# A change to a kernel

A Trainium2 kernel in raw Bass. Each change is traced through the code before it is run; then its result is given, and at the end why.

## The inputs

From the reference program:

~~~python
kernel_name = 'mk_macaron_d1_jaxref_r4_378d84'
~~~

The reference program's inputs, by name, type and shape:

~~~text
L0_attn_x: float32 [4, 1024, 256]
L0_attn_log_dt: float32 [256]
L0_attn_log_A_real: float32 [256, 32]
L0_attn_A_imag: float32 [256, 32]
L0_attn_C_real: float32 [256, 32]
L0_attn_C_imag: float32 [256, 32]
L0_attn_W: float32 [256, 256]
L0_attn_b: float32 [256]
L0_ffn_w1_w: float32 [1024, 256]
L0_ffn_w1_s: float32 [1024]
L0_ffn_w2_w: float32 [1024, 256]
L0_ffn_w2_s: float32 [1024]
L0_ffn_h1_w: float32 [1024, 1024]
L0_ffn_h1_s: float32 [1024]
L0_ffn_h2_w: float32 [1024, 1024]
L0_ffn_h2_s: float32 [1024]
L0_ffn_w3_w: float32 [256, 1024]
L0_ffn_w3_s: float32 [256]
~~~

## The kernel

This version passes the check below. Parts that the changes do not touch are left out, as marked.

~~~python
from contextlib import ExitStack
import concourse.bass as bass
import numpy as np
from concourse import mybir
ALU = mybir.AluOpType
ACT = mybir.ActivationFunctionType
F32 = mybir.dt.float32
F32R = mybir.dt.float32r
I32 = mybir.dt.int32
AX_X = mybir.AxisListType.X
P = 128
B, L, D, N2, HID = 4, 1024, 256, 32, 1024
HALF, QUART = L // 2, L // 4
TILES = 2 * B
J = HALF // P
JQ = QUART // P
KD = D // P
KH = HID // P
NQ = 2 * J
ORDER = list(range(2 * JQ, NQ)) + list(range(2 * JQ))
EPS = 1e-5
MAGIC = 1.5 * 2.0 ** 23
TWO_PI_DOWN = float(np.nextafter(np.float32(2 * np.pi), np.float32(0)))
INV_TWO_PI = float(1 / (2 * np.pi))
LOG2E, LN2_HI, LN2_LO = 1.4426950408889634, 0.693359375, -2.12194440e-4
A8 = L // P
PAIRS = P // TILES
CH = 4
SUBS = PAIRS // CH
DBL = 7
SEEDS = DBL + 3
EXPS = SEEDS // 2
KPAR = 2 * A8 + 1 + DBL
CHUNK = 1024
STAGES = 5
WEIGHTS = (2 * KD + 2 * KH) * HID + KH * D
N_CHUNKS = WEIGHTS // CHUNK
H1_COL = 2 * KD * HID
PER_U = 3 * KH
ACT_SLOTS = 3
def frequencies():
    h = np.arange(QUART)
    mirrored = np.concatenate([h, HALF - 1 - h])
    return h, mirrored, np.concatenate([4 * h, 4 * h + 2, 2 * mirrored + 1])
def shape_constants():
# ... lines 46 to 68 left out
C_C, C_S, C_NCI, C_CD, C_SD = 0, NQ, 2 * NQ, 3 * NQ, 3 * NQ + 1
C_PH = 3 * NQ + 2
C_MRE, C_MIM = C_PH + 1, C_PH + 3
N_SMALL = C_PH + 5
def seed_at(k):
    return k // 2 + EXPS * (k % 2)
def u_bank(k):
    return 2 * (k % 2) if k < KH else k % 4
def build(nc, a, out):
    ctx = ExitStack()
    with ctx:
        def sem(name):
            return ctx.enter_context(nc.semaphore(name))
        def scratch(name, shape):
            return nc.dram_tensor(name, shape, F32, kind="Internal").ap()
        x1_d, x2_d = scratch("x1_d", (TILES * HALF, D)), scratch("x2_d", (TILES * HALF, D))
        p_d, m_d = scratch("p_d", (B * HALF, D)), scratch("m_d", (B * HALF, D))
        w_d = scratch("w_d", (P, WEIGHTS))
        kpar_d = scratch("kpar_d", (P, P * KPAR))
        kt_d = scratch("kt_d", (P, P * 2 * A8))
        arena_bytes = (nc.sbuf_usable_end - nc.sbuf_base - 64) // 32 * 32
        arena = ctx.enter_context(nc.sbuf_tensor("arena", [P, arena_bytes // 4], F32))
        base = (nc.sbuf_base - arena_bytes + 31) // 32 * 32
        size = lambda shape: 4 * int(np.prod(shape[1:]))
        def zone(start, *tensors):
            made = []
            for name, shape, *dt in tensors:
                made.append(nc.alloc_sbuf_tensor_at(name, shape, dt[0] if dt else F32, offset=base + start))
                start += (size(shape) + 31) // 32 * 32
            assert start <= arena_bytes - 32, (start, arena_bytes)
            return (*made, start)
        w1, w2, h1, h2, w3, W0 = zone(
            0, ("w1", [P, KD, HID], F32R), ("w2", [P, KD, HID], F32R), ("h1", [P, KH, HID], F32R),
            ("h2", [P, KH, HID], F32R), ("w3", [P, KH, D], F32R))
        places = [t[:, :, :].rearrange("p k n -> p (k n)") for t in (w1, w2, h1, h2, w3)]
        scales, s3, ident, small, wmax, flag, expo, stats, mv, vare, rstd, count, X0 = zone(
            W0, ("scales", [P, 4, KH]), ("s3", [P, D]), ("ident", [P, P]),
            ("small", [P, N_SMALL]), ("wmax", [P, 2]), ("flag", [P, 1], I32), ("expo", [P, J]),
            ("stats", [P, J, 6]), ("mv", [P, J, 2]), ("vare", [P, J]), ("rstd", [P, J]), ("count", [P, 1]))
        pm, odd, _ = zone(4 * H1_COL, ("pm", [P, 2, J, 2, D]), ("odd", [P, 2 * J, HALF]))
        assert _ == 4 * (H1_COL + KH * HID)
        xin, z, zhi, zlo, H0 = zone(X0, ("xin", [P, 2, J, D]), ("z", [P, J, D]), ("zhi", [P, KD, HALF], F32R),
                                    ("zlo", [P, KD, HALF], F32R))
        fold, _ = zone(X0, ("fold", [P, 4, JQ, 2, D]))
        hid00, hid01, hid10, hid11, A0 = zone(H0, *((f"hid{i}{p}", [P, KH, HALF], F32R)
                                                    for i in (0, 1) for p in ("hi", "lo")))
        hid = ((hid00, hid01), (hid10, hid11))
        act_o, gated, z2, K0 = zone(
            A0, ("act_o", [P, ACT_SLOTS, HALF]), ("gated", [P, 2, HALF]), ("z2", [P, 2, J, D]))
        ph, dec, table, kpar, kto, taps, _ = zone(
            K0, ("ph", [P, 2, CH, P]), ("dec", [P, CH, P]), ("table", [P, 2, CH, P]), ("kpar", [P, PAIRS, KPAR]),
            ("kto", [P, PAIRS * 2 * A8]), ("taps", [P, P]))
        par, tmp, ea, ek, er, et, tap8, kp, taps8, _ = zone(
            H0, ("par", [P, 5, P]), ("tmp", [P, 24, P]), ("ea", [P, SEEDS, P]), ("ek", [P, EXPS, P]),
            ("er", [P, EXPS, P]), ("et", [P, EXPS, P]), ("tap8", [P, 4, P, A8]), ("kp", [P, P, KPAR]),
            ("taps8", [P, A8]))
        assert _ <= A0
        low, stage, _ = zone(A0, ("low", [P, CHUNK], I32), ("stage", [P, STAGES, CHUNK]))
        quarter, yc, ys, ktab, wt, bias, T0 = zone(
            H0, ("quarter", [P, 6 * JQ, QUART]), ("yc", [P, NQ, 2, D]), ("ys", [P, NQ, 2, D]),
            ("ktab", [P, 2 * NQ + 1, D]), ("wt", [P, KD, D]), ("bias", [P, D]))
        sab, ga, PROD0 = zone(T0, ("sab", [P, 4, QUART]), ("ga", [P, 2, KD, HALF]))
        prod, XC0 = zone(PROD0, ("prod", [P, 4, 2, D]))
        xc, _ = zone(XC0, ("xc", [P, 2, J, D]))
        ef = prod[:, 0:2].rearrange("p i b d -> p i (b d)")
        yab = prod[:, 2:4].rearrange("p i b d -> p i (b d)")
        kpm, krot, _ = zone(T0, ("kpm", [P, 2, J, D]), ("krot", [P, 3, D]))
        assert _ <= PROD0
        kt, flip, _ = zone(XC0, ("kt", [P, P, 2, A8]), ("flip", [P, P]))
        assert XC0 >= K0
        kf2, _ = zone(XC0, ("kf2", [P, 4, JQ, D]))
        ps = ctx.enter_context(nc.psum_tensor("ps", [P, 8, 512], F32))
        s_small = sem("s_small")
# ... lines 142 to 149 left out
        s_step = sem("s_step")
        s_s3 = sem("s_s3")
        s_turns = sem("s_turns")
        s_pstep = sem("s_pstep")
# ... lines 154 to 164 left out
        s_one = sem("s_one")
        s_kpar = sem("s_kpar")
        s_phase = sem("s_phase")
        s_dbl = sem("s_dbl")
# ... lines 169 to 172 left out
        s_tap = sem("s_tap")
        s_kto = sem("s_kto")
        s_ktst = sem("s_ktst")
        s_xin = [sem("s_xin0"), sem("s_xin1")]
        s_bn = sem("s_bn")
        s_mv = sem("s_mv")
        s_stat = sem("s_stat")
        s_rstd = sem("s_rstd")
        s_z = sem("s_z")
        s_zt = sem("s_zt")
        s_zhi = sem("s_zhi")
        s_zlo = sem("s_zlo")
        s_u = sem("s_u")
        s_act = sem("s_act")
        s_gate = sem("s_gate")
        s_ghi = sem("s_ghi")
        s_hi = sem("s_hi")
        s_split = sem("s_split")
        s_o = sem("s_o")
        s_upd = sem("s_upd")
        s_x = sem("s_x")
        s_xst = sem("s_xst")
        s_stat2 = sem("s_stat2")
        s_rstd2 = sem("s_rstd2")
        s_z2 = sem("s_z2")
        s_fold = sem("s_fold")
        s_pm = sem("s_pm")
        s_pmst = sem("s_pmst")
        s_pml = [sem("s_pml0"), sem("s_pml1")]
        s_odd, s_kt, s_quart, s_wt = (sem(n) for n in ("s_odd", "s_kt", "s_quart", "s_wt"))
        s_fold2 = sem("s_fold2")
        s_flip = sem("s_flip")
        s_kpm = sem("s_kpm")
        s_kf2 = sem("s_kf2")
        s_kf = sem("s_kf")
        s_krot = sem("s_krot")
        s_xf = sem("s_xf")
# ... lines 210 to 225 left out
        block = ctx.enter_context(nc.Block())
        def bank(i, n=1):
            return ps[:, i:i + n, :].rearrange("p a b -> p (a b)")
        def rows(dram, first):
            return dram[bass.ds(first, HALF), :].rearrange("(j p) d -> p j d", p=P)
        def chunk(c):
            return slice(c * CHUNK, (c + 1) * CHUNK)
        def place(c):
            at = c * CHUNK
            for flat in places:
                n = flat.shape[1]
                if at < n:
                    return flat[:, at:at + CHUNK]
                at -= n
        H1 = slice(H1_COL, H1_COL + KH * HID)
        h1_words = h1[:, :, :].rearrange("p k n -> p (k n)").bitcast(F32)
        def load_folded(e, hh):
            for i, src in enumerate((m_d, p_d)):
                for b in range(2):
                    e.dma_start(pm[:, 1 - i, :, b, :], rows(src, (2 * hh + b) * HALF)).then_inc(s_pml[hh], 16)
        @block.sync
        def _(sp):
            sp.dma_start(par[:, :, :], a["s4d"]).then_inc(s_par, 16)
            sp.dma_start(taps8[:, :], a["taps8"]).then_inc(s_par, 16)
            sp.dma_start(small[:, :], a["small"]).then_inc(s_par, 16)
            sp.dma_start(xin[:, 0], rows(a["x"], 0)).then_inc(s_xin[0], 16)
            for c in range(N_CHUNKS):
                if c >= STAGES:
# ... lines 254 to 256 left out
                if c == 0:
                    sp.dma_start(ident[:, :], a["ident"]).then_inc(s_small, 16)
                    sp.dma_start(scales[:, :, :], a["scales"]).then_inc(s_small, 16)
                    sp.dma_start(s3[:, :], a["w3_s"]).then_inc(s_small, 16)
            sp.wait_ge(s_kp, 1)
            sp.wait_ge(s_seeds, 1)
# ... lines 263 to 274 left out
            sp.dma_start(w_d[:, H1], a["weights"][:, H1]).then_inc(s_h1d, 16)
            sp.sem_inc(s_xst, 16)
            def store_folded(first):
                sp.dma_start(rows(p_d, first), z2[:, 0]).then_inc(s_pmst, 16)
                sp.dma_start(rows(m_d, first), z2[:, 1]).then_inc(s_pmst, 16)
            def ff_moves(phase, src, dst):
                with sp.Fori(0, B) as b:
                    for g in range(2):
                        T = sp.snap(b * 2 + (phase * TILES + g))
                        here = sp.snap(b * (2 * HALF) + g * HALF)
                        after = sp.snap((b * (2 * HALF) + (g + 1) * HALF) % (TILES * HALF))
                        last_batch = sp.snap((b + (B - 1)) % B * HALF)
                        stored = sp.snap(T * 16 + 16)
                        normed = sp.snap(T + 1)
                        updated = sp.snap(T + 2)
                        folded = sp.snap(b + 1)
                        if phase == 0:
                            slice_ = sp.snap((b * 2 + g) * (PAIRS * KPAR))
                            slice_o = sp.snap((b * 2 + g) * (PAIRS * 2 * A8))
                            sp.wait_ge(s_kto, normed)
                            sp.dma_start(kpar[:, :, :].rearrange("p i n -> p (i n)"),
                                         kpar_d[:, bass.ds(slice_, PAIRS * KPAR)]).then_inc(s_kpar, 16)
                            sp.wait_ge(s_z2, normed)
                        sp.wait_ge(s_xst, stored)
                        sp.dma_start(xin[:, 1 - g], rows(src, after)).then_inc(s_xin[1 - g], 16)
                        if phase == 0 and g == 0:
                            sp.wait_ge(s_pm, folded)
                            store_folded(last_batch)
                        if phase == 0:
                            sp.wait_ge(s_kto, updated)
                            sp.dma_start(kt_d[:, bass.ds(slice_o, PAIRS * 2 * A8)], kto[:, :]).then_inc(s_ktst, 16)
                        sp.wait_ge(s_x, updated)
                        sp.dma_start(rows(dst, here), xin[:, g]).then_inc(s_xst, 16)
            sp.wait_ge(s_kpst, 16)
            ff_moves(0, a["x"], x1_d)
            sp.wait_ge(s_o, TILES)
            sp.dma_start(quarter[:, :, :], a["quarter"]).then_inc(s_quart, 16)
            sp.dma_start(wt[:, :, :], a["proj"]).then_inc(s_wt, 16)
            sp.dma_start(bias[:, :], a["bias"]).then_inc(s_wt, 16)
            sp.wait_ge(s_pmst, 32 * B + 32)
            sp.wait_ge(s_pm, B + 1)
            store_folded((B - 1) * HALF)
            sp.wait_ge(s_pmst, 32 * B + 64)
            sp.wait_ge(s_xst, 16 * TILES + 16)
            for n in range(B):
                if n == 0:
                    sp.wait_ge(s_xf, J)
                    sp.wait_ge(s_fold2, 1)
                    load_folded(sp, 1)
                    sp.wait_ge(s_krot, NQ)
                else:
                    sp.wait_ge(s_xcst, 32 * n)
                for g in range(2):
                    sp.dma_start(xc[:, g], rows(x1_d, (2 * n + g) * HALF)).then_inc(s_xcl, 16)
                if n == B - 2:
                    sp.wait_ge(s_xf, 2 * NQ)
                    sp.dma_start(xin[:, 0], rows(x2_d, 0)).then_inc(s_xin[0], 16)
                sp.wait_ge(s_xc, n + 1)
                for g in range(2):
                    sp.dma_start(rows(x2_d, (2 * n + g) * HALF), xc[:, g]).then_inc(s_xcst, 16)
            sp.wait_ge(s_uv, 2 * B)
            sp.dma_start(h1_words, w_d[:, H1]).then_inc(s_h1, 16)
            sp.wait_ge(s_xcst, 32 * B)
            ff_moves(1, x2_d, out)
            sp.wait_ge(s_xst, 16 * 2 * TILES + 16)
            sp.wait_ge(s_xin[0], 32 * (B + 1))
            sp.wait_ge(s_h1, 16)
        turns = kp[:, :, 2 * A8]
        coefficients = ((tmp[:, 22], tmp[:, 23]), (tmp[:, 2], tmp[:, 3]))
        @block.gpsimd
        def _(pool):
            nc.gpsimd.memset(expo[:, :], -0.5).then_inc(s_one, 1)
            pool.wait_ge(s_one, 1)
            def inverse_root(wait, value, done):
                pool.wait_ge(wait, value)
                nc.gpsimd.tensor_tensor(rstd[:, :], vare[:, :], expo[:, :], ALU.pow).then_inc(done, 1)
            inverse_root(s_stat, 1, s_rstd)
            G = nc.gpsimd
            steps = [0]
            def step(ins):
                ins.then_inc(s_pstep, 1)
                steps[0] += 1
                pool.wait_ge(s_pstep, steps[0])
            lift8 = lambda x: x.unsqueeze(2).to_broadcast([P, P, A8])
            pool.wait_ge(s_turns, 1)
            step(G.tensor_tensor(tap8[:, 3], lift8(turns), taps8[:, :].unsqueeze(1).to_broadcast([P, P, A8]), ALU.mult))
            for i, quarter_ in enumerate((0.25, 0.0)):
                step(G.tensor_scalar(tap8[:, 2], tap8[:, 3], quarter_, MAGIC, ALU.add, ALU.add))
                step(G.tensor_scalar(tap8[:, 2], tap8[:, 2], MAGIC, quarter_, ALU.subtract, ALU.subtract))
                step(G.tensor_tensor(tap8[:, i], tap8[:, 3], tap8[:, 2], ALU.subtract))
            pool.sem_inc(s_arg8, 1)
            growth = tap8[:, 2]
            pool.wait_ge(s_seeds, 1)
            step(G.memset(growth[:, :, 0:1], 1.0))
            for k in range(3):
                n = 1 << k
                step(G.tensor_tensor(growth[:, :, n:2 * n], growth[:, :, 0:n],
                                     ea[:, seed_at(DBL + k)].unsqueeze(2).to_broadcast([P, P, n]), ALU.mult))
            pool.wait_ge(s_fun, 8)
            lre, lim = tap8[:, 3], tap8[:, 0]
            step(G.tensor_tensor(lre, tap8[:, 0], growth, ALU.mult))
            step(G.tensor_tensor(lim, tap8[:, 1], growth, ALU.mult))
            pool.wait_ge(s_coef, 1)
            for i, (x1_, x2_) in enumerate(coefficients):
                step(G.tensor_tensor(tap8[:, 1], lift8(x1_), lre, ALU.mult))
                step(G.tensor_tensor(tap8[:, 2], lift8(x2_), lim, ALU.mult))
                step(G.tensor_tensor(kp[:, :, i * A8:(i + 1) * A8], tap8[:, 1], tap8[:, 2], ALU.add))
            pool.sem_inc(s_kp, 1)
            pool.wait_ge(s_wmax, 1)
            nc.gpsimd.partition_all_reduce(wmax[:, 1:2], wmax[:, 0:1], P, bass.bass_isa.ReduceOp.max).then_inc(s_wall, 1)
            pool.wait_ge(s_wcopy, N_CHUNKS)
            nc.gpsimd.memset(dec[:, :, :], 1.0).then_inc(s_one, 1)
            pool.wait_ge(s_one, 2)
            pool.wait_ge(s_taps0, 16)
            def raw_step(t, c):
                mine = slice(c * CH, (c + 1) * CH)
                pool.wait_ge(s_table, t * SUBS + (c + 1))
                nc.gpsimd.tensor_tensor(ph[:, c % 2], kpar[:, mine, 2 * A8:2 * A8 + 1].to_broadcast([P, CH, P]),
                                        taps[:, :].unsqueeze(1).to_broadcast([P, CH, P]), ALU.mult).then_inc(s_phase, 1)
                pool.wait_ge(s_table, t * SUBS + (c + 2))
                for k in range(DBL):
                    n = 1 << k
                    seed = kpar[:, mine, 2 * A8 + 1 + k:2 * A8 + 2 + k].to_broadcast([P, CH, n])
                    nc.gpsimd.tensor_tensor(dec[:, :, n:2 * n], dec[:, :, 0:n], seed, ALU.mult).then_inc(s_dbl, 1)
                    pool.wait_ge(s_dbl, t * (SUBS * DBL) + (c * DBL + k + 1))
            def ff_norms(phase):
                with pool.Fori(0, B) as b:
                    for g in range(2):
                        t = b * 2 + g
                        if phase == 0:
                            inverse_root(s_stat2, t + 1, s_rstd2)
                            pool.wait_ge(s_kpar, t * 16 + 16)
                            for c in range(SUBS):
                                raw_step(t, c)
                        inverse_root(s_stat, t + (2 + phase * (TILES + 1)), s_rstd)
            ff_norms(0)
            pool.wait_ge(s_u, (TILES - 1) * PER_U + 2 * KH)
            pool.wait_ge(s_h1d, 16)
            nc.gpsimd.dma_start(odd[:, :, :], a["odd"]).then_inc(s_odd, 16)
            pool.wait_ge(s_pmst, 32 * B + 32)
            load_folded(nc.gpsimd, 0)
            pool.wait_ge(s_ktst, 16 * TILES + 16)
            nc.gpsimd.dma_start(kt[:, :, :, :].rearrange("p i j a -> p (i j a)"), kt_d).then_inc(s_kt, 16)
            nc.gpsimd.dma_start(flip[:, :], a["flip"]).then_inc(s_kt, 16)
            inverse_root(s_stat2, TILES + 1, s_rstd2)
            for n in range(2 * NQ):
                q = ORDER[n % NQ]
                pool.wait_ge(s_prc, n + 1)
                nc.gpsimd.tensor_tensor(yc[:, q], prod[:, 0], prod[:, 1], ALU.add).then_inc(s_yc, 1)
                pool.wait_ge(s_prs, n + 1)
                nc.gpsimd.tensor_tensor(ys[:, q], prod[:, 2], prod[:, 3], ALU.subtract).then_inc(s_ys, 1)
            inverse_root(s_stat, TILES + 2, s_rstd)
            ff_norms(1)
        @block.scalar
        def _(act):
            A = nc.scalar.activation
            placed = [0]
            def place_weights(n):
                for c in range(placed[0], placed[0] + n):
                    act.wait_ge(s_stage[c % STAGES], 16 * (c // STAGES + 1))
                    A(place(c), stage[:, c % STAGES, :], ACT.Copy).then_inc(s_wcopy, 1)
                placed[0] += n
            act.wait_ge(s_arg, 1)
            A(et[:, 0:2], er[:, 0:2], ACT.Tanh, scale=0.5).then_inc(s_fun, 1)
            place_weights(2)
            act.wait_ge(s_arg, 2)
            A(et[:, 0:EXPS], er[:, 0:EXPS], ACT.Tanh, scale=0.5).then_inc(s_fun, 1)
            place_weights(2)
            act.wait_ge(s_arg, 3)
            A(tmp[:, 5], tmp[:, 9], ACT.Tanh, scale=0.5).then_inc(s_fun, 1)
            for i in (2, 3, 4):
                A(tmp[:, 4 + i], tmp[:, i], ACT.Sin, scale=TWO_PI_DOWN).then_inc(s_fun, 1)
            place_weights(2)
            act.wait_ge(s_arg8, 1)
            for i in (0, 1):
                A(tap8[:, i], tap8[:, i], ACT.Sin, scale=TWO_PI_DOWN).then_inc(s_fun, 1)
            place_weights(N_CHUNKS - placed[0])
            act.sem_inc(s_act, PER_U)
            def hidden(T, k, func, scale):
                act.wait_ge(s_u, T * PER_U + (k + 1))
                act.wait_ge(s_split, (T + 1) * PER_U + (k + 1 - ACT_SLOTS))
                A(act_o[:, k % ACT_SLOTS], bank(u_bank(k)), func, scale=scale).then_inc(s_act, 1)
            def gated_high(T, m):
                act.wait_ge(s_gate, (T + 1) * KH + (m + 1))
                A(hid[0][0][:, m], gated[:, m % 2], ACT.Copy).then_inc(s_ghi, 1)
            def z_high(value):
                act.wait_ge(s_zt, value)
                A(zhi[:, :, :].rearrange("p k n -> p (k n)"), bank(6, 2), ACT.Copy).then_inc(s_zhi, 1)
            def ff_activations(phase):
                with act.Fori(0, B) as b:
                    for g in range(2):
                        T = b * 2 + (phase * TILES + g)
                        for m in range(KH):
                            hidden(T, m, ACT.Silu, scales[:, 0, m:m + 1])
                            if m:
                                gated_high(T, m - 1)
                        gated_high(T, KH - 1)
                        for layer in (1, 2):
                            for m in range(KH):
                                hidden(T, layer * KH + m, ACT.Gelu, scales[:, 1 + layer, m:m + 1])
                                if phase == 0 and layer == 1 and m % 2 == 0:
                                    c = m // 2
                                    act.wait_ge(s_red, T * SUBS + (c + 1))
                                    A(ph[:, c % 2], ph[:, c % 2], ACT.Sin, scale=TWO_PI_DOWN).then_inc(s_sin, 1)
                        z_high(b * 2 + (g + 2 + phase * (TILES + 1)))
            z_high(1)
            ff_activations(0)
            for X in range(2 * B):
                act.wait_ge(s_ab, X + 1)
                if X:
                    act.wait_ge(s_ef, X)
                else:
                    act.wait_ge(s_krot, NQ)
                A(sab[:, :, :].rearrange("p i n -> p (i n)"), bank(0, 2), ACT.Copy).then_inc(s_sab, 1)
                act.wait_ge(s_yab, X + 1)
                if X >= 2 and X % 2 == 0:
                    act.wait_ge(s_pj, X // 2)
                A(ga[:, :, X % 2], yab, ACT.Gelu).then_inc(s_g, 1)
            z_high(TILES + 2)
            ff_activations(1)
        @block.vector
        def _(dve):
            V = nc.vector
            steps = [0]
            def step(ins):
                ins.then_inc(s_step, 1)
                steps[0] += 1
                dve.wait_ge(s_step, steps[0])
            def col(i):
                return small[:, i:i + 1]
            def reduce_turns(out_, x, r, quarter_):
                step(V.tensor_scalar(r, x, quarter_, MAGIC, ALU.add, ALU.add))
                step(V.tensor_scalar(r, r, MAGIC, quarter_, ALU.subtract, ALU.subtract))
                return V.tensor_tensor(out_, x, r, ALU.subtract)
            def exp_reduce(x, n):
                k_, r_ = ek[:, 0:n], er[:, 0:n]
                step(V.tensor_scalar(k_, x, LOG2E, 127.0, ALU.mult, ALU.add))
                step(V.tensor_scalar(k_, k_, 254.0, 0.0, ALU.min, ALU.max))
                step(V.tensor_scalar(k_, k_, MAGIC, -MAGIC - 127.0, ALU.add, ALU.add))
                step(V.scalar_tensor_tensor(et[:, 0:n], k_, -LN2_HI, x, ALU.mult, ALU.add))
                step(V.scalar_tensor_tensor(r_, k_, -LN2_LO, et[:, 0:n], ALU.mult, ALU.add))
                step(V.tensor_scalar(k_, k_, MAGIC + 127.0, None, ALU.add))
                return V.tensor_scalar(k_.bitcast(I32), k_.bitcast(I32), 23, None, ALU.logical_shift_left)
            def exp_finish(out_, n):
                h, r_ = et[:, 0:n], er[:, 0:n]
                step(V.tensor_scalar(r_, h, -1.0, 1.0, ALU.mult, ALU.add))
                step(V.reciprocal(r_, r_))
                step(V.scalar_tensor_tensor(r_, h, 1.0, r_, ALU.add, ALU.mult))
                return V.tensor_tensor(out_, r_, ek[:, 0:n], ALU.mult)
            checked = [0]
            def check_weights(n):
                for _ in range(n):
                    c = checked[0]
                    dve.wait_ge(s_stage[c % STAGES], 16 * (c // STAGES + 1))
                    bits = stage[:, c % STAGES, :].bitcast(I32)
                    if c == 0:
                        V.tensor_copy(low[:, :], bits).then_inc(s_wbits, 1)
                    else:
                        dve.wait_ge(s_wbits, c)
                        V.tensor_tensor(low[:, :], low[:, :], bits, ALU.bitwise_or).then_inc(s_wbits, 1)
                    checked[0] += 1
            def norm(x, z_, stat, root, root_v, done, calls):
                for j in range(J):
                    last = V.bn_stats(stats[:, j], x[:, j])
                last.then_inc(s_bn, 1)
                dve.wait_ge(s_bn, calls + 1)
                V.memset(count[:, :], 0.0)
                for j in range(J):
                    last = V.bn_aggr(mv[:, j], stats[:, j])
                last.then_inc(s_mv, 1)
                dve.wait_ge(s_mv, calls + 1)
                V.tensor_scalar(vare[:, :], mv[:, :, 1], EPS, None, ALU.add).then_inc(stat, 1)
                dve.wait_ge(root, root_v)
                for j in range(J):
                    last = V.tensor_scalar(z_[:, j], x[:, j], mv[:, j, 0:1], rstd[:, j:j + 1], ALU.subtract, ALU.mult)
                last.then_inc(done, 1)
# ... lines 551 to 553 left out
            dve.wait_ge(s_xin[0], 16)
            norm(xin[:, 0], z, s_stat, s_rstd, 1, s_z, 0)
            dve.wait_ge(s_fun, 1)
            step(exp_finish(tmp[:, 0:2], 2))
# ... lines 558 to 591 left out
            def cross(out_, x0, y0, x1, y1, op):
                V.tensor_tensor(q1, x0, y0, ALU.mult)
                step(V.tensor_tensor(q2, x1, y1, ALU.mult))
                step(V.tensor_tensor(out_, q1, q2, op))
# ... lines 596 to 608 left out
            dve.wait_ge(s_small, 48)
            V.tensor_scalar(s3[:, :], s3[:, :], 0.5, None, ALU.mult).then_inc(s_s3, 1)
            check_weights(N_CHUNKS - checked[0])
            dve.wait_ge(s_wbits, N_CHUNKS)
            step(V.tensor_scalar(low[:, :], low[:, :], 0xFFF, None, ALU.bitwise_and))
            V.tensor_reduce(wmax[:, 0:1], low[:, :], AX_X, ALU.max).then_inc(s_wmax, 1)
            def split(T, k, src, hi, lo):
                V.tensor_copy(hi, src).then_inc(s_hi, 1)
                dve.wait_ge(s_hi, T * (2 * KH) + (k - KH + 1))
                V.tensor_tensor(lo, src, hi.bitcast(F32), ALU.subtract).then_inc(s_split, 1)
            def z_low(value):
                dve.wait_ge(s_zhi, value)
                V.tensor_tensor(zlo[:, :, :].rearrange("p k n -> p (k n)"), bank(6, 2),
                                zhi[:, :, :].rearrange("p k n -> p (k n)").bitcast(F32), ALU.subtract).then_inc(s_zlo, 1)
            z_low(1)
            dve.wait_ge(s_wall, 1)
            V.tensor_copy(flag[:, :], wmax[:, 1:2]).then_inc(s_flag, 1)
            dve.sem_inc(s_split, PER_U)
            dve.sem_inc(s_gate, KH)
            for s_ in (s_x, s_kto):
                dve.sem_inc(s_, 1)
            dve.sem_inc(s_table, 2)
            dve.wait_ge(s_kpst, 16)
            dve.wait_ge(s_s3, 1)
            def turn_step(t, c):
                p_, r_ = ph[:, c % 2], table[:, c % 2]
                dve.wait_ge(s_phase, t * SUBS + (c + 1))
                dve.wait_ge(s_tap, t * SUBS + (c + 1))
                V.tensor_scalar(r_, p_, col(C_PH), MAGIC, ALU.add, ALU.add).then_inc(s_rnd, 1)
                dve.wait_ge(s_rnd, t * (2 * SUBS) + (2 * c + 1))
                V.tensor_scalar(r_, r_, MAGIC, col(C_PH), ALU.subtract, ALU.subtract).then_inc(s_rnd, 1)
                dve.wait_ge(s_rnd, t * (2 * SUBS) + (2 * c + 2))
                V.tensor_tensor(p_, p_, r_, ALU.subtract).then_inc(s_red, 1)
            def table_step(t, c):
                dve.wait_ge(s_sin, t * SUBS + (c + 1))
                dve.wait_ge(s_dbl, t * (SUBS * DBL) + (c + 1) * DBL)
                V.tensor_tensor(table[:, c % 2], ph[:, c % 2], dec[:, :, :], ALU.mult).then_inc(s_table, 1)
            upd = gated[:, :, :].rearrange("p a n -> p (a n)").rearrange("p (j d) -> p j d", j=J)
            def second_norm(g, t):
                norm(xin[:, g], z2[:, g], s_stat2, s_rstd2, t + 1, s_z2, t * 2 + 1)
            def first_fold(b):
                dve.wait_ge(s_z2, b * 2 + 1)
                V.tensor_tensor(upd, z2[:, 0], z2[:, 1], ALU.add).then_inc(s_fold, 1)
                dve.wait_ge(s_fold, b * 2 + 1)
                V.tensor_tensor(z2[:, 1], z2[:, 0], z2[:, 1], ALU.subtract).then_inc(s_fold, 1)
                dve.wait_ge(s_fold, b * 2 + 2)
                V.tensor_copy(z2[:, 0], upd).then_inc(s_pm, 1)
            def ff_vector(phase):
                prep = phase * (TILES + 1)
                norms = phase * (2 * TILES + 2)
                per = 2 if phase == 0 else 1
                with dve.Fori(0, B) as b:
                    for g in range(2):
                        T = b * 2 + (phase * TILES + g)
                        t = b * 2 + g
                        dve.wait_ge(s_x, T + 1)
                        if phase == 0 and g == 1:
                            dve.wait_ge(s_pm, b + 1)
                        for m in range(KH + 1):
                            if m < KH:
                                dve.wait_ge(s_u, T * PER_U + (m + 1))
                                dve.wait_ge(s_act, (T + 1) * PER_U + (m + 1))
                                dve.wait_ge(s_split, (T + 1) * PER_U + (m - 1 if m > 1 else 0))
                                V.scalar_tensor_tensor(gated[:, m % 2], bank(u_bank(m) + 1), scales[:, 1, m:m + 1],
                                                       act_o[:, m % ACT_SLOTS], ALU.mult, ALU.mult).then_inc(s_gate, 1)
                            if m:
                                dve.wait_ge(s_ghi, T * KH + m)
                                V.tensor_tensor(hid[0][1][:, m - 1], gated[:, (m - 1) % 2],
                                                hid[0][0][:, m - 1].bitcast(F32), ALU.subtract).then_inc(s_split, 1)
                        if phase == 0:
                            dve.wait_ge(s_pmst, b * 32 + (32 + 32 * g))
                            second_norm(1 - g, t)
                            if g == 0:
                                first_fold(b)
                        for layer in (1, 2):
                            for m in range(KH):
                                k = layer * KH + m
                                dve.wait_ge(s_act, (T + 1) * PER_U + (k + 1))
                                split(T, k, act_o[:, k % ACT_SLOTS], hid[layer % 2][0][:, m], hid[layer % 2][1][:, m])
                                if phase == 0 and layer == 1:
                                    (turn_step, table_step)[m % 2](t, m // 2)
                            if phase == 0 and layer == 1:
                                dve.wait_ge(s_tap, t * SUBS + (SUBS + 2))
                                dve.wait_ge(s_ktst, t * 16 + 16)
                                V.tensor_copy(kto[:, :], ps[:, 6, 0:PAIRS * 2 * A8]).then_inc(s_kto, 1)
                            if layer == 1:
                                dve.wait_ge(s_xin[1 - g], (b + (phase * (B + g) + g + 1)) * 16)
                                norm(xin[:, 1 - g], z, s_stat, s_rstd, t + (prep + 2), s_z, t * per + (norms + per))
                        z_low(t + (prep + 2))
                        dve.wait_ge(s_o, T + 1)
                        V.tensor_tensor(upd, bank(4, 2).rearrange("p (j d) -> p j d", j=J),
                                        s3[:, :].unsqueeze(1).to_broadcast([P, J, D]), ALU.mult).then_inc(s_upd, 1)
                        dve.wait_ge(s_upd, T + 1)
                        V.tensor_tensor(xin[:, g], xin[:, g], upd, ALU.add).then_inc(s_x, 1)
            dve.sem_inc(s_pmst, 32)
            dve.sem_inc(s_ktst, 16)
            step(V.memset(z2[:, 0], 0.0))
            step(V.memset(xin[:, 1], 0.0))
            ff_vector(0)
            dve.wait_ge(s_pmst, 32 * B + 32)
            dve.wait_ge(s_x, TILES + 1)
            second_norm(1, TILES)
            first_fold(B)
            def second_fold(hh):
                dve.wait_ge(s_pml[hh], 64)
                if hh == 0:
                    dve.wait_ge(s_xst, 16 * TILES + 16)
                else:
                    dve.wait_ge(s_xf, NQ)
                for i in range(2):
                    near, far = pm[:, i, 0:JQ], pm[:, i, JQ:J]
                    V.tensor_tensor(fold[:, 2 * i], near, far, ALU.add)
                    last = V.tensor_tensor(fold[:, 2 * i + 1], near, far, ALU.subtract)
                last.then_inc(s_fold2, 1)
# ... lines 723 to 752 left out
            def products(hh, i):
                n, q = hh * NQ + i, ORDER[i]
                xc_, xs_ = (ps[:, 2 * (i % 3) + p].rearrange("p (b d) -> p b d", b=2) for p in (0, 1))
                spread = lambda s_: ktab[:, s_].unsqueeze(1).to_broadcast([P, 2, D])
                kre, kim, kre2 = spread(q), spread(NQ + q), spread(q if q else 2 * NQ)
                dve.wait_ge(s_xf, n + 1)
# ... lines 759 to 761 left out
                else:
                    dve.wait_ge(s_yc, n)
                if i == 0 and hh:
                    dve.wait_ge(s_g, 4 * hh)
                V.tensor_tensor(prod[:, 0], xc_, kre, ALU.mult)
# ... lines 767 to 775 left out
            def sums(X):
# ... lines 777 to 787 left out
                u_ = 2 + 2 * (X % 2)
                V.tensor_tensor(ef[:, 0], ef[:, 0], bank(u_), ALU.add)
                V.tensor_tensor(ef[:, 1], ef[:, 1], bank(u_ + 1), ALU.add).then_inc(s_usum, 1)
                dve.wait_ge(s_usum, X + 1)
                if X:
# ... lines 793 to 795 left out
            def update(n):
                dve.wait_ge(s_xcl, 32 * (n + 1))
                for g in range(2):
                    last = V.tensor_tensor(xc[:, g], xc[:, g], bias[:, :].unsqueeze(1).to_broadcast([P, J, D]), ALU.add)
                last.then_inc(s_xb, 1)
                dve.wait_ge(s_xb, n + 1)
                dve.wait_ge(s_pj, n + 1)
                for g in range(2):
                    last = V.tensor_tensor(xc[:, g], xc[:, g], bank(project_bank(n, g), 2)
                                           .rearrange("p (j d) -> p j d", j=J), ALU.add)
                last.then_inc(s_xc, 1)
            dve.wait_ge(s_wt, 32)
            for hh in range(2):
# ... lines 809 to 814 left out
                else:
                    dve.wait_ge(s_xin[0], 16 * (B + 2))
                    norm(xin[:, 0], z, s_stat, s_rstd, TILES + 2, s_z, 2 * TILES + 2)
                update(2 * hh)
                sums(4 * hh + 3)
# ... lines 820 to 824 left out
        def _(pe):
            MM = nc.tensor.matmul
            def transpose_z(value):
                pe.wait_ge(s_z, value)
                for k in range(KD):
                    for j in range(J):
                        last = nc.tensor.transpose(ps[:, 6 + k, j * P:(j + 1) * P], z[:, j, k * P:(k + 1) * P],
                                                   ident[:, :])
                last.then_inc(s_zt, 1)
            pe.sem_inc(s_tap, 2)
            pe.wait_ge(s_small, 48)
            transpose_z(1)
# ... lines 837 to 839 left out
            def product(o, weight, cols, act_, n, dt, after=None):
                for k in range(n):
                    if after:
                        after(k)
                    for i, part in enumerate(act_):
                        last = MM(o, weight[:, k, cols].bitcast(dt), part[:, k].bitcast(dt),
                                  start=(k == 0 and i == 0), stop=(k == n - 1 and i == 1))
                return last
            def tap_step(t, c):
                pe.wait_ge(s_table, t * SUBS + (c + 3))
                for i in range(c * CH, (c + 1) * CH):
                    last = MM(ps[:, 6, i * 2 * A8:(i + 1) * 2 * A8], table[:, c % 2, i % CH, :], kpar[:, i, 0:2 * A8],
                              start=True, stop=True)
                last.then_inc(s_tap, 1)
            def ff_tensor(phase, dt):
                prep = phase * (TILES + 1)
                with pe.Fori(0, B) as b:
                    for g in range(2):
                        T = b * 2 + (phase * TILES + g)
# ... lines 859 to 861 left out
                        for m in range(KH):
# ... lines 863 to 867 left out
                            cols = slice(m * P, (m + 1) * P)
                            product(bank(u_bank(m)), w1, cols, (zhi, zlo), KD, dt)
                            product(bank(u_bank(m) + 1), w2, cols, (zhi, zlo), KD, dt).then_inc(s_u, 1)
                        for layer, weight in ((1, h1), (2, h2)):
                            for m in range(KH):
                                k = layer * KH + m
                                if layer == 1 and m < 4:
                                    if m % 2 == 0:
                                        pe.wait_ge(s_act, (T + 1) * PER_U + (KH - 1 + m // 2))
                                    else:
                                        pe.wait_ge(s_gate, (T + 1) * KH + (KH - 1 + m // 2))
                                else:
                                    pe.wait_ge(s_act, (T + 1) * PER_U + (k - 3))
                                if layer == 1 and m == 0 and phase == 1:
                                    pe.wait_ge(s_h1, 16)
                                ready = (lambda kk: pe.wait_ge(s_split, (T + 1) * PER_U + ((layer - 1) * KH + kk + 1)))
                                product(bank(u_bank(k)), weight, slice(m * P, (m + 1) * P), hid[(layer - 1) % 2], KH, dt,
                                        ready if m == 0 else None).then_inc(s_u, 1)
                                if phase == 0:
                                    if layer == 1 and m in (3, 5, 7):
                                        tap_step(t, (m - 3) // 2)
                                    if layer == 2 and m == 1:
                                        tap_step(t, 3)
                        if phase == 0:
                            pe.wait_ge(s_kto, t + 2)
                        transpose_z(t + (prep + 2))
                        for j in range(J):
                            o = ps[:, 4 + j // 2, (j % 2) * D:(j % 2 + 1) * D]
                            for k in range(KH):
                                if j == 0:
                                    pe.wait_ge(s_split, (T + 1) * PER_U + (2 * KH + k + 1))
                                for i in range(2):
                                    last = MM(o, hid[0][i][:, k, j * P:(j + 1) * P].bitcast(dt), w3[:, k].bitcast(dt),
                                              start=(k == 0 and i == 0), stop=(k == KH - 1 and i == 1))
                        last.then_inc(s_o, 1)
            def feed_forward(phase):
                with pe.If(long_weights != 0):
                    pe.wait_ge(s_raw, 16 * 5)
                    ff_tensor(phase, F32)
                with pe.Else():
                    ff_tensor(phase, F32R)
            feed_forward(0)
            CEE, SEE, CEO, SEO, CEE_T, SEE_T = (i * JQ for i in range(6))
            COS, SIN = 0, J
# ... lines 912 to 925 left out
            def forward(hh, i):
# ... lines 927 to 936 left out
                elif i == 2:
                    pe.wait_ge(s_x, TILES + 1)
                else:
                    pe.wait_ge(s_act, (TILES + 1) * PER_U)
                flat = lambda x: x.rearrange("p b d -> p (b d)")
                spectrum(i, [bank(2 * (i % 3) + p) for p in (0, 1)], lambda w, k: flat(pm[:, w, k]),
                         lambda w, k: flat(fold[:, w, k])).then_inc(s_xf, 1)
            def mirror_taps():
                pe.wait_ge(s_kt, 32)
                pe.wait_ge(s_zlo, TILES + 1)
                for n, i in enumerate((2, 3, 6, 7)):
                    last = MM(ps[:, 6 + n // 2, (n % 2) * D:(n % 2 + 1) * D], flip[:, :],
                              kt[:, :, :, i].rearrange("p i j -> p j i"), start=True, stop=True)
                last.then_inc(s_flip, 1)
            def taps_spectrum():
                pe.wait_ge(s_kpm, 1)
                for n in range(NQ):
                    if n == J:
                        pe.wait_ge(s_kf2, 1)
                        pe.wait_ge(s_quart, 16)
                    if n >= 2:
                        pe.wait_ge(s_krot, n - 1)
                    spectrum(n, [ps[:, 6 + n % 2, p * D:(p + 1) * D] for p in (0, 1)], lambda w, k: kpm[:, w, k],
                             lambda w, k: kf2[:, w, k]).then_inc(s_kf, 1)
            def inverse(X):
                hh, x = X // 4, X % 4
                b2, ch = x // 2, slice((x % 2) * P, (x % 2 + 1) * P)
                def part(o, src, blocks_, tab):
                    for n, q in enumerate(blocks_):
                        last = MM(o, src[:, q, b2, ch], tab(n), start=(n == 0), stop=(n == len(blocks_) - 1))
                    return last
# ... lines 968 to 980 left out
                u_ = 2 + 2 * (x % 2)
                part(bank(u_), ys, range(2 * JQ, NQ), lambda n: odd[:, SIN + n])
                part(bank(u_ + 1), yc, range(2 * JQ, NQ), lambda n: odd[:, COS + n]).then_inc(s_uv, 1)
            def project(n):
                pe.wait_ge(s_g, 2 * n + 2)
                if n == 0:
                    pe.wait_ge(s_krot, NQ)
                else:
                    pe.wait_ge(s_xc, n)
                for g in range(2):
                    for j in range(J):
                        o = ps[:, project_bank(n, g) + j // 2, (j % 2) * D:(j % 2 + 1) * D]
                        for k in range(KD):
                            last = MM(o, ga[:, g, k, j * P:(j + 1) * P], wt[:, k], start=(k == 0), stop=(k == KD - 1))
                last.then_inc(s_pj, 1)
# ... lines 996 to 1019 left out
def project_bank(n, g):
    return 4 if g else 2 if n == B - 1 else 6
NAMES = {"x": (TILES * HALF, D), "weights": (P, WEIGHTS), "scales": (P, 4, KH), "w3_s": (P, D),
         "s4d": (P, 5, P), "proj": (P, KD, D), "bias": (P, D), "quarter": (P, 6 * JQ, QUART), "odd": (P, 2 * J, HALF),
         "small": (P, N_SMALL), "taps": (P, P), "taps8": (P, A8), "ident": (P, P), "flip": (P, P)}
def blocks(m):
    return m.reshape(-1, P, m.shape[-1]).transpose(1, 0, 2)
def kernel(**inputs):
# ... lines 1028 to 1032 left out
    n_ = np.arange(QUART)
    order = np.concatenate([n_, HALF - 1 - n_, L - 1 - n_, HALF + n_])
    lay = {"x": s("x")[:, order].reshape(TILES * HALF, D)}
    lay["weights"] = np.concatenate([blocks(f(n).T).reshape(P, -1) for n in ("w1_w", "w2_w", "h1_w", "h2_w", "w3_w")], 1)
    lay["scales"] = np.stack([f(n).reshape(KH, P).T for n in ("w1_s", "w2_s", "h1_s", "h2_s")], 1)
# ... lines 1038 to 1047 left out
    for name, shape in NAMES.items():
        arrays[f"in_{name}"] = np.ascontiguousarray(lay[name]).reshape(shape)
        a[name] = nc.dram_tensor(f"in_{name}", shape, F32, kind="ExternalInput").ap()
    out = nc.dram_tensor("out_x", (TILES * HALF, D), F32, kind="ExternalOutput").ap()
# ... lines 1052 to 1058 left out
~~~

## The check

Each version is built for the chip and then run in the instruction-level simulator with its race detector on. The run must end, and the outputs must be finite and agree with the reference within bounds. A version can fail by a data race, a semaphore race, a deadlock, NaN or inf, wrong values, a read of memory that it has not written, or a refusal by the build. The simulator fills memory that was never written with NaN and refuses most reads of bytes that still belong to an earlier tile. The race detector takes semaphore waits and drains, with what follows from them, as order. Queue order serves between TensorE's matmuls and transposes, except in the row-tile case below; on another engine it does not order a compute instruction's write after an earlier compute instruction's read, whatever the distance. It also counts as data races, when nothing orders them, two engines on one PSUM bank and 32-partition quadrant, reads included; two matmuls from different row tiles of one tiling mode into one bank and quadrant; and two Pool instructions in which different Q7 cores both read or both write the same 16 partitions, the cores being counted from each operand's start partition. A wait on an engine's compute instruction covers its earlier compute instructions. Most reads of SBUF or PSUM bytes last written under another tensor's name are refused, padding included.

## Change 1, to the kernel above

~~~diff
--- before.py
+++ after.py
@@ -115,6 +115,7 @@
         hid = ((hid00, hid01), (hid10, hid11))
         act_o, gated, z2, K0 = zone(
             A0, ("act_o", [P, ACT_SLOTS, HALF]), ("gated", [P, 2, HALF]), ("z2", [P, 2, J, D]))
+        output, _ = zone(H0 + 2 * size([P, KH, HALF]), ("output", [P, J * D]))
         ph, dec, table, kpar, kto, taps, _ = zone(
             K0, ("ph", [P, 2, CH, P]), ("dec", [P, CH, P]), ("table", [P, 2, CH, P]), ("kpar", [P, PAIRS, KPAR]),
             ("kto", [P, PAIRS * 2 * A8]), ("taps", [P, P]))
@@ -189,6 +190,7 @@
         s_hi = sem("s_hi")
         s_split = sem("s_split")
         s_o = sem("s_o")
+        s_ocopy = sem("s_ocopy")
         s_upd = sem("s_upd")
         s_x = sem("s_x")
         s_xst = sem("s_xst")
@@ -307,7 +309,7 @@
                         sp.dma_start(rows(dst, here), xin[:, g]).then_inc(s_xst, 16)
             sp.wait_ge(s_kpst, 16)
             ff_moves(0, a["x"], x1_d)
-            sp.wait_ge(s_o, TILES)
+            sp.wait_ge(s_x, TILES + 1)
             sp.dma_start(quarter[:, :, :], a["quarter"]).then_inc(s_quart, 16)
             sp.dma_start(wt[:, :, :], a["proj"]).then_inc(s_wt, 16)
             sp.dma_start(bias[:, :], a["bias"]).then_inc(s_wt, 16)
@@ -339,6 +341,7 @@
             sp.wait_ge(s_xst, 16 * 2 * TILES + 16)
             sp.wait_ge(s_xin[0], 32 * (B + 1))
             sp.wait_ge(s_h1, 16)
+        halfout = output[:, :].rearrange("p (j d) -> p j d", j=J)
         turns = kp[:, :, 2 * A8]
         coefficients = ((tmp[:, 22], tmp[:, 23]), (tmp[:, 2], tmp[:, 3]))
         @block.gpsimd
@@ -397,17 +400,26 @@
                     seed = kpar[:, mine, 2 * A8 + 1 + k:2 * A8 + 2 + k].to_broadcast([P, CH, n])
                     nc.gpsimd.tensor_tensor(dec[:, :, n:2 * n], dec[:, :, 0:n], seed, ALU.mult).then_inc(s_dbl, 1)
                     pool.wait_ge(s_dbl, t * (SUBS * DBL) + (c * DBL + k + 1))
-            def ff_norms(phase):
+            def ff_pool(phase):
                 with pool.Fori(0, B) as b:
                     for g in range(2):
                         t = b * 2 + g
+                        T = b * 2 + (phase * TILES + g)
                         if phase == 0:
+                            pool.wait_ge(s_kpar, t * 16 + 16)
+                            raw_step(t, 0)
                             inverse_root(s_stat2, t + 1, s_rstd2)
-                            pool.wait_ge(s_kpar, t * 16 + 16)
-                            for c in range(SUBS):
+                            for c in range(1, SUBS):
                                 raw_step(t, c)
                         inverse_root(s_stat, t + (2 + phase * (TILES + 1)), s_rstd)
-            ff_norms(0)
+                        pool.wait_ge(s_ocopy, T + 1)
+                        nc.gpsimd.tensor_tensor(halfout, halfout, s3[:, :].unsqueeze(1).to_broadcast([P, J, D]),
+                                                ALU.mult).then_inc(s_upd, 1)
+                        pool.wait_ge(s_upd, T + 1)
+                        nc.gpsimd.tensor_tensor(xin[:, g], xin[:, g], halfout, ALU.add).then_inc(s_x, 1)
+            pool.wait_ge(s_s3, 1)
+            pool.sem_inc(s_x, 1)
+            ff_pool(0)
             pool.wait_ge(s_u, (TILES - 1) * PER_U + 2 * KH)
             pool.wait_ge(s_h1d, 16)
             nc.gpsimd.dma_start(odd[:, :, :], a["odd"]).then_inc(s_odd, 16)
@@ -424,7 +436,7 @@
                 pool.wait_ge(s_prs, n + 1)
                 nc.gpsimd.tensor_tensor(ys[:, q], prod[:, 2], prod[:, 3], ALU.subtract).then_inc(s_ys, 1)
             inverse_root(s_stat, TILES + 2, s_rstd)
-            ff_norms(1)
+            ff_pool(1)
         @block.scalar
         def _(act):
             A = nc.scalar.activation
@@ -477,6 +489,8 @@
                                     act.wait_ge(s_red, T * SUBS + (c + 1))
                                     A(ph[:, c % 2], ph[:, c % 2], ACT.Sin, scale=TWO_PI_DOWN).then_inc(s_sin, 1)
                         z_high(b * 2 + (g + 2 + phase * (TILES + 1)))
+                        act.wait_ge(s_o, T + 1)
+                        A(output[:, :], bank(4, 2), ACT.Copy).then_inc(s_ocopy, 1)
             z_high(1)
             ff_activations(0)
             for X in range(2 * B):
@@ -625,11 +639,9 @@
             V.tensor_copy(flag[:, :], wmax[:, 1:2]).then_inc(s_flag, 1)
             dve.sem_inc(s_split, PER_U)
             dve.sem_inc(s_gate, KH)
-            for s_ in (s_x, s_kto):
-                dve.sem_inc(s_, 1)
+            dve.sem_inc(s_kto, 1)
             dve.sem_inc(s_table, 2)
             dve.wait_ge(s_kpst, 16)
-            dve.wait_ge(s_s3, 1)
             def turn_step(t, c):
                 p_, r_ = ph[:, c % 2], table[:, c % 2]
                 dve.wait_ge(s_phase, t * SUBS + (c + 1))
@@ -661,7 +673,6 @@
                     for g in range(2):
                         T = b * 2 + (phase * TILES + g)
                         t = b * 2 + g
-                        dve.wait_ge(s_x, T + 1)
                         if phase == 0 and g == 1:
                             dve.wait_ge(s_pm, b + 1)
                         for m in range(KH + 1):
@@ -675,6 +686,7 @@
                                 dve.wait_ge(s_ghi, T * KH + m)
                                 V.tensor_tensor(hid[0][1][:, m - 1], gated[:, (m - 1) % 2],
                                                 hid[0][0][:, m - 1].bitcast(F32), ALU.subtract).then_inc(s_split, 1)
+                        dve.wait_ge(s_x, T + 1)
                         if phase == 0:
                             dve.wait_ge(s_pmst, b * 32 + (32 + 32 * g))
                             second_norm(1 - g, t)
@@ -695,11 +707,6 @@
                                 dve.wait_ge(s_xin[1 - g], (b + (phase * (B + g) + g + 1)) * 16)
                                 norm(xin[:, 1 - g], z, s_stat, s_rstd, t + (prep + 2), s_z, t * per + (norms + per))
                         z_low(t + (prep + 2))
-                        dve.wait_ge(s_o, T + 1)
-                        V.tensor_tensor(upd, bank(4, 2).rearrange("p (j d) -> p j d", j=J),
-                                        s3[:, :].unsqueeze(1).to_broadcast([P, J, D]), ALU.mult).then_inc(s_upd, 1)
-                        dve.wait_ge(s_upd, T + 1)
-                        V.tensor_tensor(xin[:, g], xin[:, g], upd, ALU.add).then_inc(s_x, 1)
             dve.sem_inc(s_pmst, 32)
             dve.sem_inc(s_ktst, 16)
             step(V.memset(z2[:, 0], 0.0))
@@ -884,7 +891,7 @@
                                 product(bank(u_bank(k)), weight, slice(m * P, (m + 1) * P), hid[(layer - 1) % 2], KH, dt,
                                         ready if m == 0 else None).then_inc(s_u, 1)
                                 if phase == 0:
-                                    if layer == 1 and m in (3, 5, 7):
+                                    if layer == 1 and m in (4, 6, 7):
                                         tap_step(t, (m - 3) // 2)
                                     if layer == 2 and m == 1:
                                         tap_step(t, 3)
~~~

### Trace

1. The diff, hunk by hunk.
 - `zone(H0 + 2 * size([P, KH, HALF]), ("output", [P, J * D]))`: new F32 buffer of 4096 bytes.
 - `s_ocopy`: new semaphore.
 - sync: the `quarter`/`wt`/`bias` loads wait on `s_x` instead of `s_o`.
 - `halfout`: a [P,4,256] view of `output`.
 - Pool: `raw_step(t, 0)` goes ahead of the `s_stat2` root. Pool now scales `halfout` and adds it into `xin[:, g]`, with `s_upd`, `s_x`, a wait on `s_s3` and the seed of `s_x`.
 - ACT: copies banks 4-5 to `output` after `z_high`.
 - DVE: loses the `s_x` seed, the `s_s3` wait and the update block with its `s_o` and `s_upd` waits. Its `s_x` wait moves behind the gate loop.
 - PE: taps 0..2 are issued after m = 4, 6, 7.

2. Where does `output` lie? `size([P,8,512])` = 16384, so it starts at H0+32768, the start of `hid10`, and covers `hid10[:, 0:2]`. ACT writes it after `act.wait_ge(s_o, T + 1)`. PE reads `hid10` in layer 2, before the w3 products whose last one increments `s_o`; that wait covers them. DVE writes `hid10` in layer 1 and reads it back in the `lo` subtract. PE's `ready` waits see all eight of those `s_split` increments, so they also precede `s_o`.

3. Can the next `hid10` write run over Pool's reads? At T=0, DVE needs `s_x` ≥ 1, the seed. At T=1 it needs 2, which is the xin add of tile 0, the last reader of `halfout`. At T=15 it needs 16. The wait stands before layer 1, whose split makes the first `hid10` write. DVE rewrites all eight slices, so PE reads no bytes named `output`. The next ACT write of `output` follows that tile's splits through PE's `s_o`. Closed.

4. Prep and the middle phase use the same bytes. `par`/`tmp` and the rest precede tile 0's layer 1 as before. `quarter` ends at 12288, `yc` at 28672, `ys` at 45056, so `output` meets `ys[2]` and `ys[3]`. Pool's `ys` write waits on `s_prs` from DVE, which has passed `dve.wait_ge(s_x, TILES + 1)`. That orders even Pool's own earlier read. The DMAs wait for `s_x` ≥ 9.

5. Removed DVE wait on `s_o`: the gate loop of T+1 writes `hid[0][1]`, and PE's w3 products of T read it. Are these still ordered? DVE first does `dve.wait_ge(s_ghi, T * KH + m)`. For T=1, m=1 this needs 9, an ACT increment behind ACT's wait on `s_o` ≥ 1. ACT's own `hid[0][0]` writes lie behind that same wait. Both are ordered after the products.

6. `gated` no longer holds the update; `upd` remains in `first_fold`. DVE's last gate subtract reads `gated[:, 1]`, then `first_fold` writes over it. Between them stand `dve.wait_ge(s_bn, ...)` and `s_z2` in `second_norm`, and a wait on later DVE instructions covers earlier ones. ACT's reads are covered by `s_ghi`. The g=1 loop waits on `s_pm` ≥ b+1 before rewriting `gated`. For the next g=0, the prior tile's splits are all required by `(T+1)*PER_U`.

7. Banks 4-5: only ACT reads them now. PE rewrites them at the end of T+1, behind `s_split` increments that DVE makes after `s_x` ≥ T+2, hence after `s_ocopy`. The other products use banks 0..3, since `u_bank(m)+1` is at most 3. Forward block i=2 waits on `s_x` ≥ 9. The copy reads banks 4-5 while DVE's `z_low` reads 6-7, so there is no conflict.

8. `xin`: does Pool see the DMA's bytes without waiting on `s_xin`? DVE waited and normed them, `s_z` reached PE's transposes, and `s_o` and `s_ocopy` follow. DVE's last reads of that slot are covered by the same `s_z`. Store DMAs wait on `s_x` ≥ T+2. The reload of `xin[1-g]` waits on `s_xst` ≥ 16T+16 and, in phase 0, on `s_z2` ≥ T+1, so `second_norm` has read it. The norm for T+1 reads the other slot.

9. Pool legality: `output`, `s3` and `xin` are F32 in SBUF. The Trainium skill's PSUM page says GpSimd cannot touch PSUM; no Pool operand is there. The in-place multiply is followed by `pool.wait_ge(s_upd, T + 1)`. `s3` is last written by DVE, with `s_s3` awaited by Pool. `xin` and `output` are [P, ...] from partition 0, so the cores keep their partitions.

10. Counts: `s_x` is seeded to 1 by Pool and then takes one per tile, also from Pool; add 0 cannot come before the seed. `s_upd` and `s_ocopy` each have one source and reach T+1. Phase 1 starts at T=8 with `s_x`=9. DVE's wait for 9 is met at once.

11. Does the new Pool order block? `raw_step(t, 0)` waits on `s_table` ≥ 4t+1 and 4t+2; with seed 2 these need only tables of earlier tiles. It overwrites `ph[:, 0]` and `dec`, last read by tables (t-1,2) and (t-1,3), both covered. `kpar` for t needs `s_kto` ≥ t+1 and sync past `s_x` ≥ t+1, both from tile t-1. Then `s_stat2` needs DVE through the gate loop and `s_x` ≥ t+1, already given by Pool. No cycle. `vare` and `rstd` handoffs keep their waits.

12. Taps: (m-3)//2 for 4, 6, 7 is 0, 1, 2. `turn_step(2)` at DVE m=4 needs `s_tap` ≥ 4t+3, tap 0. PE issues it after product m=4, which needs ACT count 9 (k=8), and table 0 from DVE m=1. `turn_step(3)` at m=6 needs tap 1, issued after product m=6, which needs ACT count 11 (k=10); table 1 comes at DVE m=3. ACT's Sin c=3 precedes hidden m=7, which neither requires. Tap 2 needs table 2 at DVE m=5, whose Sin c=2 follows tap 0. Tap 3 stays. The `kto` copy awaits all four.

13. End-of-tile cycle: ACT waits on `s_o`; PE needs the layer-2 splits, `s_kto` and `s_z`, all DVE work before `z_low`. `z_high` is before the copy, so `z_low` finishes. Pool's last root precedes its `s_ocopy` wait, and DVE's norm gets it. No loop.

14. Values: copy, times half-scaled `s3`, then add is the same arithmetic in the same order. The left-out waits at 859-867 are unaltered and not relied on. The riskiest access is `output` over live `hid10`, closed by `act.wait_ge(s_o, T + 1)` and by DVE's `s_x` wait ahead of layer 1. The forecast is a pass.

Verdict before the run: it passes the check (chance of passing: 87 in 100).

### Result

The version passed the check.

## Why change 1 passed

A near version was refused by the build:

~~~text
ValueError: I-618 (InstTensorTensor): ins[0], tensor 'ps', is in PSUM, which the Pool engine (nc.gpsimd) cannot read or write, and the compiler refuses it. Issue this instruction on nc.vector or nc.scalar, or give it a tensor in SBUF
  line 1056, in kernel: build(nc, a, out)
  line 344, in build: @block.gpsimd
  line 421, in _: ff_pool(0)
  line 414, in ff_pool: nc.gpsimd.tensor_tensor(halfout, bank(4, 2).rearrange("p (j d) -> p j d", j=J),
~~~

From that version to this one (the hunks that bear on the fault; 2 others are left out):

~~~diff
--- before.py
+++ after.py
@@ -116,4 +116,5 @@
         act_o, gated, z2, K0 = zone(
             A0, ("act_o", [P, ACT_SLOTS, HALF]), ("gated", [P, 2, HALF]), ("z2", [P, 2, J, D]))
+        output, _ = zone(H0 + 2 * size([P, KH, HALF]), ("output", [P, J * D]))
         ph, dec, table, kpar, kto, taps, _ = zone(
             K0, ("ph", [P, 2, CH, P]), ("dec", [P, CH, P]), ("table", [P, 2, CH, P]), ("kpar", [P, PAIRS, KPAR]),
@@ -190,4 +191,5 @@
         s_split = sem("s_split")
         s_o = sem("s_o")
+        s_ocopy = sem("s_ocopy")
         s_upd = sem("s_upd")
         s_x = sem("s_x")
@@ -411,8 +413,7 @@
                                 raw_step(t, c)
                         inverse_root(s_stat, t + (2 + phase * (TILES + 1)), s_rstd)
-                        pool.wait_ge(s_o, T + 1)
-                        nc.gpsimd.tensor_tensor(halfout, bank(4, 2).rearrange("p (j d) -> p j d", j=J),
-                                                s3[:, :].unsqueeze(1).to_broadcast([P, J, D]), ALU.mult)\
-                            .then_inc(s_upd, 1)
+                        pool.wait_ge(s_ocopy, T + 1)
+                        nc.gpsimd.tensor_tensor(halfout, halfout, s3[:, :].unsqueeze(1).to_broadcast([P, J, D]),
+                                                ALU.mult).then_inc(s_upd, 1)
                         pool.wait_ge(s_upd, T + 1)
                         nc.gpsimd.tensor_tensor(xin[:, g], xin[:, g], halfout, ALU.add).then_inc(s_x, 1)
@@ -489,4 +490,6 @@
                                     A(ph[:, c % 2], ph[:, c % 2], ACT.Sin, scale=TWO_PI_DOWN).then_inc(s_sin, 1)
                         z_high(b * 2 + (g + 2 + phase * (TILES + 1)))
+                        act.wait_ge(s_o, T + 1)
+                        A(output[:, :], bank(4, 2), ACT.Copy).then_inc(s_ocopy, 1)
             z_high(1)
             ff_activations(0)
~~~

The riskiest point is where the feed-forward result leaves PSUM. Pool now does the scaling, but the result is in banks 4 and 5. ACT bridges this with `A(output[:, :], bank(4, 2), ACT.Copy)` behind `act.wait_ge(s_o, T + 1)`; Pool starts only at `pool.wait_ge(s_ocopy, T + 1)` and multiplies `halfout` in SBUF.

The near version gave Pool `bank(4, 2)` directly. The message names I-618, `ins[0]`, tensor `ps`, as PSUM that the Pool engine cannot read or write. The Trainium skill's page on PSUM states the same rule: GpSimd has no PSUM access. The near version also had no ACT copy.

The second risk is that `output` covers `hid10[:, 0:2]` (H0+32768, 4096 bytes). PE's layer-2 reads of `hid10` precede the w3 products that end in `s_o`, so the copy cannot overwrite live data. DVE's `dve.wait_ge(s_x, T + 1)`, ahead of layer 1, keeps the next split off these bytes until Pool's add has read them. Every slice of `hid10` is rewritten before PE reads it again.

Taking the update off DVE also removed its `s_o` wait. `dve.wait_ge(s_ghi, T * KH + m)` replaces it: at T=1, m=1 it needs 9, which ACT posts only after its own `s_o` wait of tile 0.

The trace in hindsight. The deciding steps are 2, 3 and 9: `output` is dead space when ACT fills it, Pool finishes before DVE rewrites it, and no Pool operand is in PSUM. Step 5 closes the removed wait.

Step 7 is false in "only ACT reads them now": in the middle section DVE's `products` reads `ps[:, 2 * (i % 3) + p]`, banks 4 and 5 at i%3 = 2. The claim holds within the feed-forward passes.

Step 4 takes `s_prs` as DVE's; that increment is in left-out lines. The pass settles, for the simulator, the moved taps of step 12, the Pool order of step 11 and the byte overlaps. A chip run: not run.

To carry over. When work on a matmul result moves to Pool, check that each operand is in SBUF and that another engine first copies the result out of PSUM; then check that the landing bytes are dead until Pool's last read, and which waits the removed block took with it.
